# A change to a kernel

A Trainium2 kernel in raw Bass. Each change is traced through the code before it is run; then its result is given, and at the end why.

## The inputs

From the reference program:

~~~python
kernel_name = 'mk_macaron_d1_jaxref_r8_d026f2'
~~~

The reference program's inputs, by name, type and shape:

~~~text
L0_attn_x: float32 [16, 256, 128]
L0_attn_Wq: float32 [128, 128]
L0_attn_Wk: float32 [128, 128]
L0_attn_Wv: float32 [128, 128]
L0_attn_Wo: float32 [128, 128]
L0_ffn_ln1_scale: float32 [128]
L0_ffn_ln1_shift: float32 [128]
L0_ffn_wq: float32 [128, 128]
L0_ffn_wk: float32 [128, 128]
L0_ffn_wv: float32 [128, 128]
L0_ffn_wo: float32 [128, 128]
L0_ffn_bo: float32 [128]
L0_ffn_ln2_scale: float32 [128]
L0_ffn_ln2_shift: float32 [128]
L0_ffn_gate_w: float32 [128, 8]
L0_ffn_w1: float32 [8, 128, 256]
L0_ffn_w2: float32 [8, 128, 256]
L0_ffn_w3: float32 [8, 256, 128]
~~~

## The kernel

This version passes the check below. Parts that the changes do not touch are left out, as marked.

~~~python
from contextlib import ExitStack
import concourse.bass as bass
from concourse import mybir
F32 = mybir.dt.float32
F16 = mybir.dt.float16
BF16 = mybir.dt.bfloat16
U32 = mybir.dt.uint32
ALU = mybir.AluOpType
ACT = mybir.ActivationFunctionType
AX = mybir.AxisListType
P = 128
B = 16
T = 2
NT = B * T
H = 16
HD = P // H
G = 4
S = G
GH = H // G
LOADS = 16 * 5
VC = 2 * HD + 1
E = 8
HID = 256
# ... lines 24 to 29 stand in the diff
        self.eng, self.sem, self.base, self.n = eng, sem, base, 0
    def link(self, ins):
        ins.then_inc(self.sem, 1)
        self.n += 1
        self.eng.wait_ge(self.sem, self.base + self.n)
    def end(self, n):
        assert self.n == n, (self.n, n)
def tile_at(array, b):
    return array[:, b, :, :]
def build(nc, x, Wq, Wk, Wv, Wo, ln1_s, ln1_b, wq, wk, wv, wo, bo, ln2_s, ln2_b, gate_w, w1, w2, w3, out):
    ctx = ExitStack()
    def sb(name, shape, dt=F32):
        return ctx.enter_context(nc.sbuf_tensor(name, shape, dt))
    with ctx:
        x_all = sb("x_all", [P, B, T, P])
        yb = sb("yb", [P, T, P])
        y2 = sb("y2", [P, T, P])
        h2t_all = sb("h2t_all", [P, NT, P])
        gates = sb("gates", [P, NT, E])
        route = sb("route", [P, NT, E])
        top = sb("top", [P, NT, 8])
        topi = sb("topi", [P, NT, 8], U32)
        topf = sb("topf", [P, NT, 2])
        prob = sb("prob", [P, NT, 3])
        onehot = sb("onehot", [P, NT, E])
# ... lines 55 to 63 left out
        ident16 = sb("ident16", [P, P], F16)
        identb = sb("identb", [P, P], BF16)
        maskb = sb("maskb", [P, GH, P], BF16)
        sel = sb("sel", [P, 2, 2, G, 4, 4, HD], F16)
        iota_e = sb("iota_e", [P, E])
        half = sb("half", [P, NT])
        st = sb("st", [P, NT, 6])
        mv = sb("mv", [P, NT, 2])
        rs = sb("rs", [P, 6, NT])
        st2 = sb("st2", [P, T, 6])
        mv2 = sb("mv2", [P, T, 2])
# ... lines 75 to 83 stand in the diff
        kst = sb("kst", [P, G, T * P], F16)
        qst = sb("qst", [P, G, GH, T * P], F16)
        v_hl = sb("v_hl", [P, T, H, VC], F16)
        negm = sb("negm", [P, 2, T, GH], F16)
        pf = sb("pf", [P, 2, 3, GH, P])
        p_hi = sb("p_hi", [P, 2, 3, GH, P], F16)
        p_lo = sb("p_lo", [P, 2, 3, GH, P], F16)
        pv_sb = sb("pv_sb", [P, T, H, VC])
        rden = sb("rden", [P, T, H])
        num = sb("num", [P, T, H, HD])
        cx = sb("cx", [P, T, P])
# ... lines 95 to 100 stand in the diff
        banks_n = ctx.enter_context(nc.psum_tensor("banks_n", [P, 3, 512], F32))
        banks_t = ctx.enter_context(nc.psum_tensor("banks_t", [P, 3, 512], F32))
        bank_pv = ctx.enter_context(nc.psum_tensor("bank_pv", [P, 512], F32))
        mx = ctx.enter_context(nc.psum_tensor("bank_mx", [P, 512], F32))
# ... lines 105 to 116 stand in the diff
                       **sems(n, of_soft if soft else of_linear)) for n, soft in enumerate((True, False, True))]
# ... lines 118 to 125 stand in the diff
        order = ["b1", "b3", "b6", "b8"]
        def fill_no(ph, b, name):
            per = 4 if ph["soft"] else 2
            return b * per + order.index(name)
        @block.tensor
        def _(pe):
            def fill(ph, b, name):
                if not (isinstance(b, int) and b == 0 and name == "b1"):
                    pe.wait_ge(ph["emptied"], fill_no(ph, b, name))
            def front_turn(ph, b):
                pe.wait_ge(ph["xn_in"], b + 1)
                for t in range(T):
                    ins = nc.tensor.transpose(psum[0][:, t * P:(t + 1) * P], xn[:, t, :], ident[:, :])
                ins.then_inc(ph["turn_done"], 1)
            def front_v(ph, b):
                pe.wait_ge(ph["ht_in"], b + 1)
                if not (isinstance(b, int) and b == 0):
                    pe.wait_ge(ph["v_out"], b)
                for t in range(T):
                    ins = nc.tensor.matmul(psum[1][:, t * P:(t + 1) * P], ht[:, t * P:(t + 1) * P], w_v[ph["w"]][:, :],
                                           start=(t == 0), stop=True, skip_group_check=True)
# ... lines 147 to 187 stand in the diff
                for t in range(T):
                    ins = nc.tensor.transpose(mx[:, t * P:(t + 1) * P], cx[:, t, :], ident[:, :])
                ins.then_inc(ph["filled"], 1)
            def back_wo(ph, b):
                fill(ph, b, "b3")
                for t in range(T):
                    ins = nc.tensor.matmul(mx[:, t * P:(t + 1) * P], cxt[:, t * P:(t + 1) * P], w_o[ph["w"]][:, :],
                                           start=(t == 0), stop=True, skip_group_check=True)
# ... lines 196 to 202 left out
            def back_gate(ph, b):
                fill(ph, b, "b8")
                for t in range(T):
                    ins = nc.tensor.matmul(mx[:, t * E:(t + 1) * E], h2t[:, t * P:(t + 1) * P], gw[:, :],
                                           start=(t == 0), stop=True, skip_group_check=True)
                ins.then_inc(ph["filled"], 1)
# ... lines 209 to 215 stand in the diff
                for j in range(GH):
                    for c, (tq, tk) in enumerate(((0, 0), (1, 1), (1, 0))):
                        ins = nc.tensor.matmul(banks_n[:, c, j * P:(j + 1) * P], qst[:, g, j, tq * P:(tq + 1) * P],
                                               kst[:, g, tk * P:(tk + 1) * P],
                                               start=(c == 2 and j == 0), stop=True, skip_group_check=True)
                ins.then_inc(ph["scored"], 1)
            def turned(ph, b, g):
# ... lines 223 to 229 stand in the diff
                if not (isinstance(b, int) and b == 0 and g < free):
                    pe.wait_ge(ph["exped"], b * S + g + 1 - free)
                for c, (tk, tq) in enumerate(((0, 0), (1, 1), (0, 1))):
                    ins = nc.tensor.matmul(banks[:, c, :], kst[:, g, tk * P:(tk + 1) * P],
                                           qst[:, g, :, tq * P:(tq + 1) * P],
                                           start=True, stop=not ph["soft"], skip_group_check=True)
                    for j in range(GH if ph["soft"] else 0):
                        ins = nc.tensor.matmul(banks_t[:, c, j * P:(j + 1) * P],
                                               negm[:, g % 2, tq, j:j + 1].to_broadcast([P, P]), ident16[:, :],
# ... lines 239 to 245 stand in the diff
                for j in range(GH):
                    h = GH * g + j
                    for tq, blocks in enumerate((((0, 0),), ((0, 2), (1, 1)))):
                        o = (tq * (H // 2) + h % (H // 2)) * VC
                        todo = [(src, tk, c) for tk, c in blocks for src in (p_hi, p_lo)]
                        for i, (src, tk, c) in enumerate(todo):
                            ins = nc.tensor.matmul(bank_pv[:, o:o + VC], src[:, g % 2, c, j, :],
                                                   v_hl[:, tk, h, :], start=(i == 0), stop=(i == len(todo) - 1),
                                                   skip_group_check=True)
                ins.then_inc(ph["pv_done"], 1)
            def next_natural(ph, b, g, last):
                if ph["soft"] and g + 1 < S:
                    natural(ph, b, g + 1)
                elif ph["soft"] and not last:
                    natural(ph, b + 1, 0)
            def iteration(ph, b, place=2, last=False):
                for g in range(S):
                    next_natural(ph, b, g, last)
# ... lines 264 to 267 left out
                    turned(ph, b, g)
# ... lines 269 to 295 left out
            def experts(m):
                K = E * HC
                def down(c, k):
                    e, hc = divmod(k, HC)
                    pe.wait_ge(m["hid_in"], c * K + k + 1)
                    if hc == 0 and not (isinstance(c, int) and c == 0 and e < 2):
                        pe.wait_ge(m["added"], c * E + e - 1)
                    for t in range(CH):
                        ins = nc.tensor.matmul(psum[4 + e % 2][:, t * P:(t + 1) * P],
                                               hid[:, k % 2, t * P:(t + 1) * P], w3s[:, e, hc, :],
                                               start=(hc == 0 and t == 0), stop=(hc == HC - 1), skip_group_check=True)
                    ins.then_inc(m["down_done"], 1)
                def chunk(c, first=False):
                    for k in range(K):
                        e, hc = divmod(k, HC)
                        if not (first and k < 2):
                            pe.wait_ge(m["hid_in"], c * K + k - 1)
                        for w in range(2):
                            ins = nc.tensor.matmul(psum[2 * (k % 2) + w][:, :], w12[:, e, w, hc * P:(hc + 1) * P],
# ... lines 315 to 319 left out
                        elif not first:
                            down(c - 1, K - 1)
                chunk(0, first=True)
                with pe.Fori(1, NT // CH) as c:
                    chunk(c)
                down(NT // CH - 1, K - 1)
            pe.wait_ge(w_in, weights_in)
            pe.wait_ge(consts, 1)
            for n, ph in enumerate(phases):
# ... lines 329 to 364 stand in the diff
                if ph["soft"]:
                    if not (isinstance(b, int) and b == 0 and g < 2):
                        sc.wait_ge(ph["p_lo_in"], b * S + g - 1)
                    nc.scalar.activation(pf[:, g % 2, :, :, :].rearrange(flat),
                                         banks_t[:, :, :].rearrange("p a b -> p (a b)"), ACT.Exp,
                                         scale=HD ** -0.5).then_inc(ph["exped"], 1)
                else:
                    if not (isinstance(b, int) and b == 0 and g < 2):
                        sc.wait_ge(ph["pv_done"], b * S + g - 1)
                    nc.scalar.copy(p_hi[:, g % 2, :, :, :].rearrange(flat),
                                   (banks_t if g % 2 else banks_n)[:, :, :].rearrange("p a b -> p (a b)")).then_inc(ph["p_hi_in"], 1)
            def p_high(ph, b, g):
                if not ph["soft"]:
                    return
                sc.wait_ge(ph["masked"], b * S + g + 1)
                if not (isinstance(b, int) and b == 0 and g < 2):
                    sc.wait_ge(ph["pv_done"], b * S + g - 1)
                flat = "p a b c -> p (a b c)"
                nc.scalar.copy(p_hi[:, g % 2, :, :, :].rearrange(flat), pf[:, g % 2, :, :, :].rearrange(flat))\
                    .then_inc(ph["p_hi_in"], 1)
            def pv_read(ph, b, hf):
                sc.wait_ge(ph["pv_done"], b * S + 2 * (hf + 1))
                nc.scalar.copy(pv_sb[:, :, hf * 8:(hf + 1) * 8, :],
                               bank_pv[:, 0:T * 8 * VC].rearrange("p (t h d) -> p t h d", t=T, h=8))\
                    .then_inc(ph["pv_out"], 1)
            def ctx_turned(ph, b):
                sc.wait_ge(ph["filled"], fill_no(ph, b, "b1") + 1)
                nc.scalar.copy(cxt[:, :], mx[:, 0:T * P]).then_inc(ph["emptied"], 1)
            def h2_turned(ph, b):
                sc.wait_ge(ph["filled"], fill_no(ph, b, "b6") + 1)
# ... lines 395 to 398 left out
            def gates_out(ph, b):
                sc.wait_ge(ph["filled"], fill_no(ph, b, "b8") + 1)
# ... lines 401 to 419 left out
            def attention(ph):
# ... lines 421 to 425 left out
                p_high(ph, B - 1, S - 1)
# ... lines 427 to 434 left out
            def experts(m):
                K = E * HC
                sc.wait_ge(m["route_in"], 1)
                nc.scalar.activation(prob[:, :, 0], prob[:, :, 0], ACT.Exp).then_inc(m["e_in"], 1)
                def chunk(c, first=False):
                    for k in range(K):
                        sc.wait_ge(m["up_done"], c * K + k + 1)
                        if not (first and k < 2):
                            sc.wait_ge(m["hid_in"], c * K + k - 1)
                        nc.scalar.activation(act_s[:, k % 2, :], psum[2 * (k % 2)][:, :], ACT.Silu)\
                            .then_inc(m["silu_in"], 1)
                chunk(0, first=True)
                with sc.Fori(1, NT // CH) as c:
                    chunk(c)
            sc.wait_ge(w_in, weights_in)
            for n, ph in enumerate(phases):
                attention(ph)
                if ph["soft"]:
# ... lines 453 to 467 stand in the diff
                for t in range(T):
                    ins = nc.vector.tensor_scalar(xn[:, t, :], x_all[:, b, t, :], of(mv[:, :, 0], t),
                                                  of(rs[:, 5 if ph["soft"] else 1, :], t), ALU.subtract, ALU.mult)
                ins.then_inc(ph["xn_in"], 1)
            def back_y(ph, b):
                def of(array, t):
                    return array[:, bass.ds(T * b + t, 1)]
                for t in range(T):
                    ins = nc.vector.tensor_scalar(yb[:, t, :], x_all[:, b, t, :], of(mv[:, :, 0], t),
                                                  of(rs[:, 1, :], t), ALU.subtract, ALU.mult)
                ins.then_inc(ph["y_in"], 1)
            def front_ht(ph, b):
                ve.wait_ge(ph["turn_done"], b + 1)
                if ph["soft"]:
                    nc.vector.tensor_scalar(ht[:, :], psum[0][:, 0:T * P], ln[:, 0:1], ln[:, 1:2], ALU.mult, ALU.add)\
                        .then_inc(ph["ht_in"], 1)
                else:
                    nc.vector.tensor_copy(ht[:, :], psum[0][:, 0:T * P]).then_inc(ph["ht_in"], 1)
# ... lines 486 to 536 stand in the diff
                ve.wait_ge(ph["scored"], b * S + g + 1)
                nc.vector.tensor_reduce(negm[:, g % 2, 0, :], banks_n[:, 0, :].rearrange("p (h k) -> p h k", h=GH),
                                        AX.X, ALU.max, negate=True)
                nc.vector.tensor_reduce(negm[:, g % 2, 1, :],
                                        banks_n[:, 1:3, :].rearrange("p c (h k) -> p h c k", h=GH),
                                        AX.XY, ALU.max, negate=True).then_inc(ph["negm_in"], 1)
            def p_low(ph, b, g):
                ve.wait_ge(ph["p_hi_in"], b * S + g + 1)
                flat = "p a b c -> p (a b c)"
                lo, hi = p_lo[:, g % 2, :, :, :].rearrange(flat), p_hi[:, g % 2, :, :, :].rearrange(flat)
                if ph["soft"]:
                    nc.vector.tensor_tensor(lo, pf[:, g % 2, :, :, :].rearrange(flat), hi, ALU.subtract)\
                        .then_inc(ph["p_lo_in"], 1)
                else:
                    nc.vector.tensor_tensor(lo, (banks_t if g % 2 else banks_n)[:, :, :].rearrange("p a b -> p (a b)"), hi, ALU.subtract)\
                        .then_inc(ph["exped"], 1)
            def back_context(ph, b):
                c = Chain(ve, ph["cv_back"], b * ph["back_links"])
                ve.wait_ge(ph["pv_out"], 2 * b + 2)
                if ph["soft"]:
                    c.link(nc.vector.tensor_tensor(num[:, :, :, :], pv_sb[:, :, :, 0:HD], pv_sb[:, :, :, HD + 1:VC],
                                                   ALU.add))
                    c.link(nc.vector.reciprocal(rden[:, :, :], pv_sb[:, :, :, HD]))
                else:
                    c.link(nc.vector.tensor_scalar(rden[:, :, :], pv_sb[:, :, :, HD], 1e-6, None, ALU.max))
                    nc.vector.tensor_tensor(num[:, :, :, :], pv_sb[:, :, :, 0:HD], pv_sb[:, :, :, HD + 1:VC], ALU.add)
                    c.link(nc.vector.reciprocal(rden[:, :, :], rden[:, :, :]))
# ... lines 564 to 566 left out
            def back_add(ph, b):
                ve.wait_ge(ph["filled"], fill_no(ph, b, "b3") + 1)
                src = mx[:, 0:T * P].rearrange("p (t d) -> p t d", t=T)
# ... lines 570 to 575 left out
                ve.wait_ge(ph["y_bias"], b + 1)
                nc.vector.tensor_tensor(y2[:, :, :], src, yb[:, :, :], ALU.add).then_inc(ph["emptied"], 1)
                ve.wait_ge(ph["emptied"], fill_no(ph, b, "b3") + 1)
# ... lines 579 to 583 left out
                nc.vector.scalar_tensor_tensor(x_all[:, b, :, :], y2[:, :, :], 0.5, x_all[:, b, :, :],
                                               ALU.mult, ALU.add).then_inc(ph["x_in"], 1)
                c.end(ph["back_links"])
            def back_norm(ph, b):
                ve.wait_ge(ph["rstd2"], b + 1)
# ... lines 589 to 630 left out
            def experts(ph, m):
                c = Chain(ve, m["chain"], 0)
                ve.wait_ge(ph["emptied"], fill_no(ph, B - 1, "b8") + 1)
                ve.wait_ge(ph["x_in"], B)
# ... lines 635 to 643 left out
                ve.wait_ge(m["e_in"], 1)
# ... lines 645 to 653 left out
                c.link(nc.vector.tensor_tensor(route[:, :, :], route[:, :, :], onehot[:, :, :], ALU.add))
                K = E * HC
                def product(cc, k):
                    ve.wait_ge(m["silu_in"], cc * K + k + 1)
                    if not (isinstance(cc, int) and cc == 0 and k < 2):
                        ve.wait_ge(m["down_done"], cc * K + k - 1)
                    nc.vector.tensor_tensor(hid[:, k % 2, :], psum[2 * (k % 2) + 1][:, :], act_s[:, k % 2, :],
                                            ALU.mult).then_inc(m["hid_in"], 1)
                def add(cc, e):
                    ve.wait_ge(m["down_done"], cc * K + HC * (e + 1))
                    if not (isinstance(cc, int) and cc == 0 and e == 0):
                        ve.wait_ge(m["added"], cc * E + e)
                    for t in range(CH):
                        y = x_all[:, :, :, :].rearrange("p b t d -> p (b t) d")[:, bass.ds(cc * CH + t, 1), :]\
                            .rearrange("p a d -> p (a d)")
                        r = route[:, bass.ds(cc * CH + t, 1), e:e + 1].rearrange("p a b -> p (a b)")
                        ins = nc.vector.scalar_tensor_tensor(y, psum[4 + e % 2][:, t * P:(t + 1) * P], r, y,
                                                             ALU.mult, ALU.add)
                    ins.then_inc(m["added"], 1)
                def chunk(cc, first=False):
                    for k in range(K):
                        product(cc, k)
                        if k >= 2 and k % 2 == 0:
                            add(cc, k // 2 - 1)
                        if k == 0 and not first:
                            add(cc - 1, E - 1)
                chunk(0, first=True)
                with ve.Fori(1, NT // CH) as cc:
# ... lines 682 to 688 stand in the diff
                attention(ph)
                if not ph["soft"]:
                    ve.wait_ge(ph["emptied"], fill_no(ph, B - 1, "b3") + 1)
                if ph["soft"]:
                    experts(ph, mixtures[n // 2])
        @block.gpsimd
        def _(gp):
            pools = sem("pools")
            c = Chain(gp, pools, 0)
            def diag(t, fill=1.0):
                c.link(nc.gpsimd.memset(t, 0.0))
                c.link(nc.gpsimd.affine_select(out=t, in_=t, pattern=[[-1, P]], compare_op=ALU.not_equal, fill=fill,
# ... lines 701 to 704 left out
            c.link(nc.gpsimd.memset(maskb[:, :, :], 0.0))
            c.link(nc.gpsimd.affine_select(out=maskb[:, :, :], in_=maskb[:, :, :], pattern=[[0, GH], [-1, P]],
                                           compare_op=ALU.is_ge, fill=BIG, base=0, channel_multiplier=1))
            c.link(nc.gpsimd.memset(sel[:, :, :, :, :, :, :], 0.0))
            for k, rows in enumerate((((0, 1), (2,)), ((0, 2), (1,)))):
                for part, blocks in enumerate(rows):
                    for r in blocks:
                        at = sel[:, k, part, :, :, r, :]
# ... lines 713 to 736 stand in the diff
                                        ALU.add).then_inc(ph["y_bias"], 1)
            def back_rstd(ph, b):
                c = Chain(gp, ph["cp_back"], b)
                gp.wait_ge(ph["stats2"], b + 1)
                apart(gp)
                c.link(nc.gpsimd.tensor_scalar(rs2[:, 0, :], mv2[:, :, 1], EPS, None, ALU.add))
                nc.gpsimd.tensor_tensor(rs2[:, 1, :], rs2[:, 0, :], half[:, 0:T], ALU.pow).then_inc(ph["rstd2"], 1)
            def causal(ph, b, g):
                def select(src):
                    at = src[:, g % 2, 0:2, :, :].rearrange("p a b c -> p (a b c)")
                    return nc.gpsimd.affine_select(out=at, in_=at, pattern=[[0, 2 * GH], [1, P]],
                                                   compare_op=ALU.is_ge, fill=0.0, base=0, channel_multiplier=-1)
                gp.wait_ge(ph["exped"], b * S + g + 1)
                apart(gp)
                if ph["soft"]:
                    select(pf).then_inc(ph["masked"], 1)
                else:
                    select(p_hi)
                    select(p_lo).then_inc(ph["p_lo_in"], 1)
            def iteration(ph, b, place=2):
                for g in range(S):
                    causal(ph, b, g)
                    if ph["soft"] and g == 0 and place > 1:
                        back_rstd(ph, b - 2)
# ... lines 761 to 767 stand in the diff
                    iteration(ph, b)
                if ph["soft"]:
                    back_rstd(ph, B - 2)
                    back_bias(ph, B - 1)
                    back_rstd(ph, B - 1)
            gp.wait_ge(w_in, weights_in)
            for ph in phases:
# ... lines 775 to 781 stand in the diff
                    sy.dma_start(dst, src).then_inc(w_in, 16)
                    n += 1
            for k, src in enumerate((ln1_s, ln1_b, ln2_s, ln2_b)):
                sy.dma_start(ln[:, k:k + 1], src.rearrange("(p a) -> p a", a=1)).then_inc(w_in, 16)
                n += 1
            sy.dma_start(bo_b[:, :], bo.unsqueeze(0).to_broadcast([P, P])).then_inc(w_in, 16)
            sy.dma_start(gw[:, :], gate_w).then_inc(w_in, 16)
            n += 2
# ... lines 790 to 838 stand in the diff
            sy.wait_ge(mixtures[1]["added"], NT // CH * E)
            sy.dma_start(out.rearrange("b (t p) d -> p b t d", p=P), x_all[:, :, :, :]).then_inc(outs, 16)
            sy.wait_ge(outs, 16)
_INS = ["L0_attn_x", "L0_attn_Wq", "L0_attn_Wk", "L0_attn_Wv", "L0_attn_Wo", "L0_ffn_ln1_scale", "L0_ffn_ln1_shift",
        "L0_ffn_wq", "L0_ffn_wk", "L0_ffn_wv", "L0_ffn_wo", "L0_ffn_bo", "L0_ffn_ln2_scale", "L0_ffn_ln2_shift",
# ... lines 844 to 859 left out
~~~

## The check

Each version is built for the chip and then run in the instruction-level simulator with its race detector on. The run must end, and the outputs must be finite and agree with the reference within bounds. A version can fail by a data race, a semaphore race, a deadlock, NaN or inf, wrong values, a read of memory that it has not written, or a refusal by the build. The simulator fills memory that was never written with NaN and refuses most reads of bytes that still belong to an earlier tile. The race detector takes semaphore waits and drains, with what follows from them, as order. Queue order serves between TensorE's matmuls and transposes, except in the row-tile case below; on another engine it does not order a compute instruction's write after an earlier compute instruction's read, whatever the distance. It also counts as data races, when nothing orders them, two engines on one PSUM bank and 32-partition quadrant, reads included; two matmuls from different row tiles of one tiling mode into one bank and quadrant; and two Pool instructions in which different Q7 cores both read or both write the same 16 partitions, the cores being counted from each operand's start partition. A wait on an engine's compute instruction covers its earlier compute instructions. Most reads of SBUF or PSUM bytes last written under another tensor's name are refused, padding included.

## Change 1, to the kernel above

~~~diff
--- before.py
+++ after.py
@@ -24,6 +24,7 @@
 HC = HID // P
 CH = 4
 EPS = 1e-5
+STATS = (range(0, 6), range(6, NT))
 BIG = -1e30
 class Chain:
     def __init__(self, eng, sem, base):
@@ -75,9 +76,6 @@
         rs2 = sb("rs2", [P, 2, T])
         xn = sb("xn", [P, T, P])
         ht = sb("ht", [P, T * P])
-        qk_f = sb("qk_f", [P, 2, T * P])
-        qk_hi = sb("qk_hi", [P, 2, T * P], F16)
-        qk_lo = sb("qk_lo", [P, 2, T * P], F16)
         q_all = sb("q_all", [P, B, G, T * P], F16)
         k_all = sb("k_all", [P, B, G, T * P], F16)
         v_all = sb("v_all", [P, B, T, H, VC], F16)
@@ -95,6 +93,10 @@
         cxt = sb("cxt", [P, T * P])
         n2 = sb("n2", [P, T, P])
         h2t = sb("h2t", [P, T * P])
+        qk_hi, qk_lo = [a[:, :, :, :, :].rearrange("p a b c d -> p (a b c d)")[:, 0:2 * 2 * T * P]
+                        .rearrange("p (n k m) -> p n k m", n=2, k=2) for a in (p_hi, p_lo)]
+        qk_f = pf[:, :, :, :, :].rearrange("p a b c d -> p (a b c d)")[:, 0:2 * T * P]\
+            .rearrange("p (k m) -> p k m", k=2)
         spare = pf[:, :, :, :, :].rearrange("p a b c d -> p (a b c d)")
         act_s = spare[:, 0:2 * CH * P].rearrange("p (a b) -> p a b", a=2)
         hid = spare[:, 2 * CH * P:4 * CH * P].rearrange("p (a b) -> p a b", a=2)
@@ -105,12 +107,13 @@
         psum = [banks_n[:, n, :] for n in range(3)] + [banks_t[:, n, :] for n in range(3)]
         def sem(name):
             return ctx.enter_context(nc.semaphore(name))
-        x_in, w_in, consts, outs, passed = sem("x_in"), sem("w_in"), sem("consts"), sem("outs"), sem("passed")
-        weights_in = 16 * 22
+        x_in, w_in, consts, outs, passed = [sem("tokens_in_0"), sem("tokens_in_1")], sem("w_in"), sem("consts"), sem("outs"), sem("passed")
+        w_moe = sem("w_moe")
+        weights_in, moe_in = 16 * 14, 16 * 8
         def sems(n, names):
             return {name: sem(f"{name}_{n}") for name in names.split()}
         both = ("filled emptied stats rstd xn_in hi_in v_hi turned exped p_hi_in p_lo_in pv_done pv_out cx_in cv_back "
-                "cp_front ht_in v_done qk_done v_out qk_out spread_done q_out k_out turn_done ")
+                "cp_front ht_in v_done qk_done v_out qk_out spread_done act_spread dve_spread turn_done ")
         of_soft = both + "y_in y_bias scored negm_in masked stats2 rstd2 n2_in cp_back x_in h2_in"
         of_linear = both + "neg_in exp_in full_in"
         phases = [dict(soft=soft, w=0 if soft else 1, back_links=4 if soft else 2,
@@ -118,8 +121,8 @@
         mixtures = [dict(**sems(f"m{n}", "up_done silu_in hid_in down_done added route_in chain e_in"))
                     for n in range(2)]
         for n, ph in enumerate(phases):
-            ph["qk_loaded"] = [sem(f"qk_loaded_{n}_{g}") for g in range(G)]
-            ph["v_loaded"] = [sem(f"v_loaded_{n}_{g}") for g in range(G)]
+            ph["qk_loaded"] = [sem(f"qk_loaded_{n}_{hf}") for hf in range(2)]
+            ph["v_loaded"] = [sem(f"v_loaded_{n}_{hf}") for hf in range(2)]
         block = ctx.enter_context(nc.Block())
         def apart(eng):
             eng.sem_inc(passed, 1)
@@ -147,41 +150,46 @@
                 ins.then_inc(ph["v_done"], 1)
             def front_qk(ph, b):
                 if not (isinstance(b, int) and b == 0):
-                    pe.wait_ge(ph["qk_out"], b)
+                    pe.wait_ge(ph["qk_out" if ph["soft"] else "full_in"], b)
                 for k in range(2):
                     ins = nc.tensor.matmul(psum[2][:, k * 256:(k + 1) * 256], w_qk[ph["w"]][:, k, :], ht[:, :],
                                            start=(k == 0), stop=True, skip_group_check=True)
                 ins.then_inc(ph["qk_done"], 1)
-            def front_spread(ph, b):
+            def front_spread(ph, b, buf):
                 pe.wait_ge(ph["qk_out"], b + 1)
-                for k, out_sem in enumerate(("q_out", "k_out")):
-                    if not (isinstance(b, int) and b == 0):
-                        pe.wait_ge(ph[out_sem], b * 2)
+                for k in range(2):
                     for g in range(G):
-                        bank = (psum[3:] + [bank_pv])[2 * k + g // 2]
+                        n = 2 * k + g // 2
+                        if g % 2 == 0 and n in (0, 3) and not (isinstance(b, int) and b == 0):
+                            if n == 0:
+                                pe.wait_ge(ph["act_spread"], b * 3)
+                            else:
+                                pe.wait_ge(ph["dve_spread"], b)
+                        bank = (psum[3:] + [bank_pv])[n]
                         for part, src in enumerate((qk_hi, qk_lo)):
                             ins = nc.tensor.matmul(bank[:, g % 2 * 256:(g % 2 + 1) * 256],
                                                    sel[:, k, part, g, :, :, :].rearrange("p a b c -> p (a b c)"),
-                                                   src[:, k, :], start=(g % 2 == 0 and part == 0), stop=(part == 1),
-                                                   skip_group_check=True)
+                                                   src[:, buf, k, :], start=(g % 2 == 0 and part == 0),
+                                                   stop=(part == 1), skip_group_check=True)
                         if g % 2:
                             ins.then_inc(ph["spread_done"], 1)
+            def front_step(ph, b, buf, first=False, last=False):
+                front_v(ph, b)
+                front_qk(ph, b)
+                if not last:
+                    front_turn(ph, b + 1)
+                if not first:
+                    front_spread(ph, b - 1, 1 - buf)
             def front(ph):
                 front_turn(ph, 0)
-                front_v(ph, 0)
-                front_qk(ph, 0)
-                front_turn(ph, 1)
-                with pe.Fori(1, B - 1) as b:
-                    front_v(ph, b)
-                    front_spread(ph, b - 1)
-                    front_qk(ph, b)
-                    front_turn(ph, b + 1)
-                front_v(ph, B - 1)
-                front_spread(ph, B - 2)
-                front_qk(ph, B - 1)
-                front_spread(ph, B - 1)
-                pe.wait_ge(ph["q_out"], 2 * B)
-                pe.wait_ge(ph["k_out"], 2 * B)
+                front_step(ph, 0, 0, first=True)
+                with pe.Fori(1, B - 1, 2) as b:
+                    front_step(ph, b, 1)
+                    front_step(ph, b + 1, 0)
+                front_step(ph, B - 1, 1, last=True)
+                front_spread(ph, B - 1, 1)
+                pe.wait_ge(ph["act_spread"], 3 * B)
+                pe.wait_ge(ph["dve_spread"], B)
             def back_turn(ph, b):
                 pe.wait_ge(ph["cx_in"], b + 1)
                 fill(ph, b, "b1")
@@ -209,7 +217,7 @@
             def natural(ph, b, g):
                 if not (isinstance(b, int) and b == 0 and g == 0):
                     pe.wait_ge(ph["negm_in"], b * S + g)
-                pe.wait_ge(ph["qk_loaded"][g], LOADS * (b + 1))
+                pe.wait_ge(ph["qk_loaded"][g // 2], LOADS * (b + 1))
                 for c in range(2):
                     nc.tensor.matmul(banks_n[:, c, :], identb[:, :], maskb[:, :, :].rearrange("p a b -> p (a b)"),
                                      start=True, stop=False, skip_group_check=True)
@@ -223,7 +231,7 @@
                 if ph["soft"]:
                     pe.wait_ge(ph["negm_in"], b * S + g + 1)
                 else:
-                    pe.wait_ge(ph["qk_loaded"][g], LOADS * (b + 1))
+                    pe.wait_ge(ph["qk_loaded"][g // 2], LOADS * (b + 1))
                 banks, free = (banks_t, 1) if ph["soft"] or g % 2 else (banks_n, 2)
                 if not ph["soft"]:
                     free = 2
@@ -239,7 +247,7 @@
                                                start=False, stop=True, skip_group_check=True)
                 ins.then_inc(ph["turned"], 1)
             def values(ph, b, g):
-                pe.wait_ge(ph["v_loaded"][g], 16 * (b + 1))
+                pe.wait_ge(ph["v_loaded"][g // 2], 16 * (b + 1))
                 pe.wait_ge(ph["p_lo_in"], b * S + g + 1)
                 if g % 2 == 0 and not (isinstance(b, int) and b == 0 and g == 0):
                     pe.wait_ge(ph["pv_out"], 2 * b + g // 2)
@@ -329,36 +337,43 @@
                 attention(ph)
                 if ph["soft"]:
                     pe.wait_ge(ph["h2_in"], B)
+                    pe.wait_ge(w_moe, moe_in)
                     experts(mixtures[n // 2])
         @block.scalar
         def _(sc):
-            def spread_q(ph, b):
-                for n in range(2):
+            def spread_out(ph, b):
+                for n, (dst, half_of) in enumerate(((q_all, 0), (q_all, 1), (k_all, 0))):
                     sc.wait_ge(ph["spread_done"], 4 * b + n + 1)
-                    nc.scalar.copy(q_all[:, b, 2 * n:2 * n + 2, :].rearrange("p a b -> p (a b)"), psum[3 + n][:, :])\
-                        .then_inc(ph["q_out"], 1)
-            def qk_high(ph, b):
-                if ph["soft"]:
-                    sc.wait_ge(ph["qk_done"], b + 1)
-                    nc.scalar.copy(qk_hi[:, :, :].rearrange("p a b -> p (a b)"), psum[2][:, :])\
-                        .then_inc(ph["hi_in"], 1)
+                    nc.scalar.copy(dst[:, b, 2 * half_of:2 * half_of + 2, :].rearrange("p a b -> p (a b)"),
+                                   psum[3 + n][:, :]).then_inc(ph["act_spread"], 1)
+            def qk_high(ph, b, buf):
+                sc.wait_ge(ph["qk_done"], b + 1)
+                hi = qk_hi[:, buf, :, :].rearrange("p a b -> p (a b)")
+                if ph["soft"]:
+                    nc.scalar.copy(hi, psum[2][:, :]).then_inc(ph["hi_in"], 1)
                 else:
-                    sc.wait_ge(ph["neg_in"], b + 1)
-                    nc.scalar.activation(qk_f[:, :, :], qk_f[:, :, :], ACT.Exp).then_inc(ph["exp_in"], 1)
+                    if not (isinstance(b, int) and b == 0):
+                        sc.wait_ge(ph["qk_out"], b)
+                    nc.scalar.activation(qk_f[:, :, :].rearrange("p a b -> p (a b)"), psum[2][:, :], ACT.Exp)\
+                        .then_inc(ph["exp_in"], 1)
                     sc.wait_ge(ph["full_in"], b + 1)
-                    nc.scalar.copy(qk_hi[:, :, :], qk_f[:, :, :]).then_inc(ph["hi_in"], 1)
+                    nc.scalar.copy(hi, qk_f[:, :, :].rearrange("p a b -> p (a b)")).then_inc(ph["hi_in"], 1)
             def v_high(ph, b):
                 sc.wait_ge(ph["v_done"], b + 1)
                 nc.scalar.copy(v_all[:, b, :, :, 0:HD], psum[1][:, 0:T * P].rearrange("p (t h d) -> p t h d", t=T, h=H))\
                     .then_inc(ph["v_hi"], 1)
+            def front_step(ph, b, buf, first=False):
+                v_high(ph, b)
+                qk_high(ph, b, buf)
+                if not first:
+                    spread_out(ph, b - 1)
             def front(ph):
-                v_high(ph, 0)
-                qk_high(ph, 0)
-                with sc.Fori(1, B) as b:
-                    v_high(ph, b)
-                    spread_q(ph, b - 1)
-                    qk_high(ph, b)
-                spread_q(ph, B - 1)
+                front_step(ph, 0, 0, first=True)
+                with sc.Fori(1, B - 1, 2) as b:
+                    front_step(ph, b, 1)
+                    front_step(ph, b + 1, 0)
+                front_step(ph, B - 1, 1)
+                spread_out(ph, B - 1)
             def exps(ph, b, g):
                 sc.wait_ge(ph["turned"], b * S + g + 1)
                 flat = "p a b c -> p (a b c)"
@@ -453,15 +468,14 @@
                     experts(mixtures[n // 2])
         @block.vector
         def _(ve):
-            def front_stats(ph):
-                for n in range(NT):
+            def front_stats(ph, part):
+                for n in STATS[part]:
                     ins = nc.vector.bn_stats(st[:, n, :], x_all[:, n // T, n % T, :])
                 ins.then_inc(ph["stats"], 1)
-                ve.wait_ge(ph["stats"], 1)
-                for n in range(NT):
+                ve.wait_ge(ph["stats"], 2 * part + 1)
+                for n in STATS[part]:
                     ins = nc.vector.bn_aggr(mv[:, n, :], st[:, n, :])
                 ins.then_inc(ph["stats"], 1)
-                ve.wait_ge(ph["rstd"], 1)
             def front_norm(ph, b):
                 def of(array, t):
                     return array[:, bass.ds(T * b + t, 1)]
@@ -486,51 +500,57 @@
             def qk_elu(ph, b):
                 if ph["soft"]:
                     return
-                flat = "p a b -> p (a b)"
-                ve.wait_ge(ph["qk_done"], b + 1)
-                nc.vector.tensor_scalar(qk_f[:, :, :].rearrange(flat), psum[2][:, :], 0.0, None, ALU.min)\
-                    .then_inc(ph["neg_in"], 1)
+                flat = qk_f[:, :, :].rearrange("p a b -> p (a b)")
                 ve.wait_ge(ph["exp_in"], b + 1)
-                nc.vector.scalar_tensor_tensor(qk_f[:, :, :].rearrange(flat), psum[2][:, :], 0.0,
-                                               qk_f[:, :, :].rearrange(flat), ALU.max, ALU.add)\
+                nc.vector.tensor_scalar(flat, flat, 1.0, None, ALU.min).then_inc(ph["neg_in"], 1)
+                ve.wait_ge(ph["neg_in"], b + 1)
+                nc.vector.scalar_tensor_tensor(flat, psum[2][:, :], 0.0, flat, ALU.max, ALU.add)\
                     .then_inc(ph["full_in"], 1)
-            def qk_low(ph, b):
-                flat = "p a b -> p (a b)"
+            def qk_low(ph, b, buf):
                 ve.wait_ge(ph["hi_in"], b + 1)
-                nc.vector.tensor_tensor(qk_lo[:, :, :].rearrange(flat),
-                                        psum[2][:, :] if ph["soft"] else qk_f[:, :, :].rearrange(flat),
-                                        qk_hi[:, :, :].rearrange(flat), ALU.subtract).then_inc(ph["qk_out"], 1)
-            def spread_k(ph, b):
-                for n, bank in enumerate((psum[5], bank_pv)):
-                    ve.wait_ge(ph["spread_done"], 4 * b + n + 3)
-                    nc.vector.tensor_copy(k_all[:, b, 2 * n:2 * n + 2, :].rearrange("p a b -> p (a b)"), bank[:, :])\
-                        .then_inc(ph["k_out"], 1)
+                nc.vector.tensor_tensor(qk_lo[:, buf, :, :].rearrange("p a b -> p (a b)"),
+                                        psum[2][:, :] if ph["soft"] else qk_f[:, :, :].rearrange("p a b -> p (a b)"),
+                                        qk_hi[:, buf, :, :].rearrange("p a b -> p (a b)"), ALU.subtract)\
+                    .then_inc(ph["qk_out"], 1)
+            def spread_out(ph, b):
+                ve.wait_ge(ph["spread_done"], 4 * b + 4)
+                nc.vector.tensor_copy(k_all[:, b, 2:4, :].rearrange("p a b -> p (a b)"), bank_pv[:, :])\
+                    .then_inc(ph["dve_spread"], 1)
             def v_low(ph, b):
                 ve.wait_ge(ph["v_hi"], b + 1)
                 nc.vector.tensor_tensor(v_all[:, b, :, :, HD + 1:VC],
                                         psum[1][:, 0:T * P].rearrange("p (t h d) -> p t h d", t=T, h=H),
                                         v_all[:, b, :, :, 0:HD], ALU.subtract).then_inc(ph["v_out"], 1)
+            def front_step(ph, b, buf, first=False, last=False, before_last=False):
+                v_low(ph, b)
+                if not last:
+                    front_ht(ph, b + 1)
+                if not (last or before_last):
+                    front_norm(ph, b + 2)
+                qk_elu(ph, b)
+                qk_low(ph, b, buf)
+                if not first:
+                    spread_out(ph, b - 1)
             def front(ph):
-                front_stats(ph)
+                if ph is phases[0]:
+                    ve.wait_ge(x_in[0], 16)
+                front_stats(ph, 0)
+                ve.wait_ge(ph["rstd"], 1)
                 front_norm(ph, 0)
                 front_ht(ph, 0)
                 front_norm(ph, 1)
-                v_low(ph, 0)
-                qk_elu(ph, 0)
-                qk_low(ph, 0)
-                front_ht(ph, 1)
-                with ve.Fori(1, B - 1) as b:
-                    front_norm(ph, b + 1)
-                    v_low(ph, b)
-                    qk_elu(ph, b)
-                    qk_low(ph, b)
-                    front_ht(ph, b + 1)
-                    spread_k(ph, b - 1)
-                v_low(ph, B - 1)
-                qk_elu(ph, B - 1)
-                qk_low(ph, B - 1)
-                spread_k(ph, B - 2)
-                spread_k(ph, B - 1)
+                front_step(ph, 0, 0, first=True)
+                if ph is phases[0]:
+                    ve.wait_ge(x_in[1], 16)
+                front_stats(ph, 1)
+                ve.wait_ge(ph["rstd"], 2)
+                with ve.Fori(1, B - 3, 2) as b:
+                    front_step(ph, b, 1)
+                    front_step(ph, b + 1, 0)
+                front_step(ph, B - 3, 1)
+                front_step(ph, B - 2, 0, before_last=True)
+                front_step(ph, B - 1, 1, last=True)
+                spread_out(ph, B - 1)
             def maxima(ph, b, g):
                 if not ph["soft"]:
                     return
@@ -682,7 +702,6 @@
                     chunk(cc)
                 add(NT // CH - 1, E - 1)
                 ve.wait_ge(m["added"], NT // CH * E)
-            ve.wait_ge(x_in, 16)
             ve.wait_ge(w_in, weights_in)
             ve.wait_ge(consts, 1)
             for n, ph in enumerate(phases):
@@ -713,24 +732,25 @@
                         c.link(nc.gpsimd.affine_select(out=at, in_=at, pattern=[[-32, G], [-8, 4], [-1, HD]],
                                                        compare_op=ALU.not_equal, fill=1.0, base=0,
                                                        channel_multiplier=1))
-            c.link(nc.gpsimd.memset(v_all[:, :, :, :, :].rearrange("p a b c d -> p (a b c d)"), 1.0))
+            c.link(nc.gpsimd.memset(v_all[:, :, :, :, HD:HD + 1].rearrange("p a b c d -> p (a b c) d"), 1.0))
             c.link(nc.gpsimd.memset(qst[:, :, :, :].rearrange("p a b c -> p (a b c)"), 0.0))
             c.link(nc.gpsimd.memset(half[:, :], -0.5))
             nc.gpsimd.iota(iota_e[:, :], pattern=[[1, E]], base=0, channel_multiplier=0,
                            allow_small_or_imprecise_dtypes=True).then_inc(consts, 1)
-            def front_rstd(ph):
-                c = Chain(gp, ph["cp_front"], 0)
-                gp.wait_ge(ph["stats"], 2)
-                c.link(nc.gpsimd.tensor_scalar(rs[:, 0, :], mv[:, :, 1], EPS, None, ALU.add))
+            def front_rstd(ph, part):
+                s = slice(STATS[part][0], STATS[part][-1] + 1)
+                c = Chain(gp, ph["cp_front"], part * (6 if ph["soft"] else 1))
+                gp.wait_ge(ph["stats"], 2 * part + 2)
+                c.link(nc.gpsimd.tensor_scalar(rs[:, 0, s], mv[:, s, 1], EPS, None, ALU.add))
                 if not ph["soft"]:
-                    nc.gpsimd.tensor_tensor(rs[:, 1, :], rs[:, 0, :], half[:, :], ALU.pow).then_inc(ph["rstd"], 1)
+                    nc.gpsimd.tensor_tensor(rs[:, 1, s], rs[:, 0, s], half[:, s], ALU.pow).then_inc(ph["rstd"], 1)
                     return
-                c.link(nc.gpsimd.tensor_tensor(rs[:, 1, :], rs[:, 0, :], half[:, :], ALU.pow))
-                c.link(nc.gpsimd.tensor_tensor(rs[:, 2, :], mv[:, :, 1], rs[:, 1, :], ALU.mult))
-                c.link(nc.gpsimd.tensor_tensor(rs[:, 2, :], rs[:, 2, :], rs[:, 1, :], ALU.mult))
-                c.link(nc.gpsimd.tensor_scalar(rs[:, 3, :], rs[:, 2, :], EPS, None, ALU.add))
-                c.link(nc.gpsimd.tensor_tensor(rs[:, 4, :], rs[:, 3, :], half[:, :], ALU.pow))
-                nc.gpsimd.tensor_tensor(rs[:, 5, :], rs[:, 4, :], rs[:, 1, :], ALU.mult).then_inc(ph["rstd"], 1)
+                c.link(nc.gpsimd.tensor_tensor(rs[:, 1, s], rs[:, 0, s], half[:, s], ALU.pow))
+                c.link(nc.gpsimd.tensor_tensor(rs[:, 2, s], mv[:, s, 1], rs[:, 1, s], ALU.mult))
+                c.link(nc.gpsimd.tensor_tensor(rs[:, 2, s], rs[:, 2, s], rs[:, 1, s], ALU.mult))
+                c.link(nc.gpsimd.tensor_scalar(rs[:, 3, s], rs[:, 2, s], EPS, None, ALU.add))
+                c.link(nc.gpsimd.tensor_tensor(rs[:, 4, s], rs[:, 3, s], half[:, s], ALU.pow))
+                nc.gpsimd.tensor_tensor(rs[:, 5, s], rs[:, 4, s], rs[:, 1, s], ALU.mult).then_inc(ph["rstd"], 1)
             def back_bias(ph, b):
                 gp.wait_ge(ph["y_in"], b + 1)
                 nc.gpsimd.tensor_tensor(yb[:, :, :], yb[:, :, :], bo_b[:, :].unsqueeze(1).to_broadcast([P, T, P]),
@@ -761,7 +781,8 @@
                     if ph["soft"] and g == 1 and place > 0:
                         back_bias(ph, b - 1)
             def attention(ph):
-                front_rstd(ph)
+                front_rstd(ph, 0)
+                front_rstd(ph, 1)
                 iteration(ph, 0, place=0)
                 iteration(ph, 1, place=1)
                 with gp.Fori(2, B) as b:
@@ -775,7 +796,8 @@
                 attention(ph)
         @block.sync
         def _(sy):
-            sy.dma_start(x_all[:, :, :, :], x.rearrange("b (t p) d -> p b t d", p=P)).then_inc(x_in, 16)
+            for n, bs in enumerate((slice(0, STATS[0][-1] // T + 1), slice(STATS[0][-1] // T + 1, B))):
+                sy.dma_start(x_all[:, bs, :, :], x.rearrange("b (t p) d -> p b t d", p=P)[:, bs]).then_inc(x_in[n], 16)
             n = 0
             for k, (q_, k_, v_, o_) in enumerate(((wq, wk, wv, wo), (Wq, Wk, Wv, Wo))):
                 for dst, src in ((w_qk[k][:, 0, :], q_), (w_qk[k][:, 1, :], k_), (w_v[k][:, :], v_), (w_o[k][:, :], o_)):
@@ -790,49 +812,44 @@
             for e0 in (0, 4):
                 for k, src in enumerate((w1, w2)):
                     sy.dma_start(w12[:, e0:e0 + 4, k, :], src[e0:e0 + 4].rearrange("e d h -> d e h"))\
-                        .then_inc(w_in, 16)
-                    n += 1
+                        .then_inc(w_moe, 16)
             for c in range(HC):
                 for e0 in (0, 4):
                     sy.dma_start(w3s[:, e0:e0 + 4, c, :],
-                                 w3[e0:e0 + 4, c * P:(c + 1) * P, :].rearrange("e h d -> h e d")).then_inc(w_in, 16)
-                    n += 1
+                                 w3[e0:e0 + 4, c * P:(c + 1) * P, :].rearrange("e h d -> h e d")).then_inc(w_moe, 16)
             assert n * 16 == weights_in, n
-            def load_qk(ph, b, g):
+            def load_qk(ph, b, hf):
+                gs = slice(2 * hf, 2 * hf + 2)
                 for j in range(GH):
                     rows = slice(32 * j, 32 * (j + 1))
-                    sy.dma_start(qst[rows, g, j, :], q_all[rows, b, g, :]).then_inc(ph["qk_loaded"][g], 16)
-                sy.dma_start(kst[:, g, :], k_all[:, b, g, :]).then_inc(ph["qk_loaded"][g], 16)
-            def load_v(ph, b, g):
-                heads = slice(GH * g, GH * (g + 1))
-                sy.dma_start(v_hl[:, :, heads, :], v_all[:, b, :, heads, :]).then_inc(ph["v_loaded"][g], 16)
-            def next_v(ph, b, g):
-                sy.wait_ge(ph["pv_done"], b * S + g + 1)
-                load_v(ph, b + 1, g)
-            def next_qk(ph, b, g):
-                sy.wait_ge(ph["turned"], b * S + g + 1)
-                load_qk(ph, b + 1, g)
+                    sy.dma_start(qst[rows, gs, j, :], q_all[rows, b, gs, :]).then_inc(ph["qk_loaded"][hf], 16)
+                sy.dma_start(kst[:, gs, :], k_all[:, b, gs, :]).then_inc(ph["qk_loaded"][hf], 16)
+            def load_v(ph, b, hf):
+                heads = slice(8 * hf, 8 * (hf + 1))
+                sy.dma_start(v_hl[:, :, heads, :], v_all[:, b, :, heads, :]).then_inc(ph["v_loaded"][hf], 16)
+            def next_v(ph, b, hf):
+                sy.wait_ge(ph["pv_done"], b * S + 2 * hf + 2)
+                load_v(ph, b + 1, hf)
+            def next_qk(ph, b, hf):
+                sy.wait_ge(ph["turned"], b * S + 2 * hf + 2)
+                load_qk(ph, b + 1, hf)
             def attention(ph):
-                sy.wait_ge(ph["q_out"], 2 * B)
-                sy.wait_ge(ph["k_out"], 2 * B)
+                sy.wait_ge(ph["act_spread"], 3 * B)
+                sy.wait_ge(ph["dve_spread"], B)
                 sy.wait_ge(ph["v_out"], B)
-                for g in range(G):
-                    load_qk(ph, 0, g)
-                for g in range(G):
-                    load_v(ph, 0, g)
-                for g in range(S):
-                    next_qk(ph, 0, g)
-                    if g >= 2:
-                        next_v(ph, 0, g - 2)
+                for hf in range(2):
+                    load_qk(ph, 0, hf)
+                for hf in range(2):
+                    load_v(ph, 0, hf)
+                next_qk(ph, 0, 0)
+                next_qk(ph, 0, 1)
+                next_v(ph, 0, 0)
                 with sy.Fori(1, B - 1) as b:
-                    for g in range(S):
-                        next_qk(ph, b, g)
-                        if g < 2:
-                            next_v(ph, b - 1, g + 2)
-                        else:
-                            next_v(ph, b, g - 2)
-                for g in range(2):
-                    next_v(ph, B - 2, g + 2)
+                    next_qk(ph, b, 0)
+                    next_v(ph, b - 1, 1)
+                    next_qk(ph, b, 1)
+                    next_v(ph, b, 0)
+                next_v(ph, B - 2, 1)
             sy.wait_ge(consts, 1)
             for ph in phases:
                 attention(ph)
~~~

### Trace

1. Hunks in order.
- `STATS` splits NT=32 into tiles 0..5 and 6..31.
- `qk_f/qk_hi/qk_lo` stop being tensors; they become views of `pf/p_hi/p_lo`, with hi/lo in two buffers.
- Semaphores: `x_in` becomes a pair, `w_moe` is new, `act_spread/dve_spread` replace `q_out/k_out`; `qk_loaded/v_loaded` become one per half.
- PE front: order v, qk, turn(b+1), spread(b-1), two trips per loop pass; the attention waits use `g // 2`; a `w_moe` wait comes before experts.
- ACT: takes three spread banks, and a direct Exp of PSUM. DVE: stats in two parts, elu by min 1, one spread bank.
- Pool: memset only of column HD of `v_all`, rstd in two parts.
- SP: x in two DMAs, MoE weights on `w_moe`, loads by halves.

2. View sizes. `p_hi` holds 2*3*4*128 = 3072 elements per partition; `[:, 0:2*2*T*P]` is 1024, split n=2, k=2, m=256. `qk_f` takes 512 of 3072 floats. The views keep the names of `p_hi`, `p_lo`, `pf`, so no foreign-name read arises, and SBUF use falls.

3. Constants. `weights_in` 14: eight projection loads, four ln, `bo_b`, `gw` make 14, as the assert demands. MoE: 2*2 for w12 and HC=2 times 2 for w3s make 8, and `moe_in` is 16*8. The printed readers of w12 and w3s are PE experts, after `pe.wait_ge(w_moe, moe_in)`.

4. Are the x halves read before they arrive? `STATS[0][-1]//T+1` = 3, so batches 0..2 ride on `x_in[0]`. DVE waits for it, then takes stats of tiles 0..5. `front_norm` 0, 1 and, inside step 0, 2 use tiles 0..5 only. `x_in[1]` is waited for before part 1, and norm(3) comes after `rstd` 2. The access that could have gone wrong, norm(2), ends exactly at tile 5.

5. Counts of stats. Part 0 brings `stats` to 1, waits 1, brings 2. Part 1 brings 3, waits `2*1+1` = 3, brings 4. Pool waits 2 and 4. The soft Pool chain has six links (rs0, rs1, rs2 twice, rs3, rs4), matching base `part * 6`; the linear one has one. Pool part 1 touches tiles 6..31 while DVE reads 0..5: disjoint. Rewriting `mv` in a later phase follows a DVE wait on its own `stats`, covering its older reads.

6. Loop trips and buffers. PE and ACT: step 0 buf 0; Fori(1,15,2) gives pairs (1,2)...(13,14) with bufs 1, 0; step 15 buf 1. DVE: Fori(1,13,2) covers 1..12, then 13, 14, 15 with bufs 1, 0, 1. `front_norm(b + 2)` reaches 14 in step 12, 15 in step 13, and none after. The spread takes `1 - buf` for b-1: step 1 reads buf 0, the last reads buf 1. All agree.

7. Can `qk_hi[buf]` be overwritten while spread(b-2) still reads it? ACT's `spread_out(b-2)` waits only for 4(b-2)+3, so bank n=3's matmuls are not covered by that wait. But `qk_high(b)` waits `qk_done` b+1, and PE issues qk(b) in step b, after spread(b-2) in step b-1. The Trainium skill's TensorE page says matmuls start and complete in program order, so that wait covers the reads. `qk_low(b)` waits `hi_in`, hence the same. DVE's read of `qk_hi[buf]` for b-2 is covered by PE's wait on `qk_out` b (soft) or `full_in` b (linear), both later on DVE.

8. PSUM of the front. psum[1]: `v_out` b before v(b), ACT's read being ordered before DVE's by `v_hi`. psum[2]: soft waits `qk_out`; linear waits `full_in`, whose instruction is the last PSUM reader, since linear `qk_low` reads `qk_f`. ACT's Exp precedes DVE's read through `exp_in`. psum[0]: turn(b+1) follows front_v(b)'s wait on `ht_in` b+1. `ht` is rewritten after `turn_done` b+2, which follows qk(b) on PE.

9. Spread banks. n=0 waits `act_spread` 3b, covering all three ACT copies of b-1; n=3 waits `dve_spread` b. For b=14: 42 and 14. In pass b=1 the loop's spread(0) waits 0, which is harmless for this phase; the previous phase's readers of banks_t and bank_pv are ordered by `qk_out` <- `hi_in` on ACT, after its exps and pv reads. In a bank, `start` only at g even, part 0, clears bits; the second half's first matmul then overwrites, and part 1 adds.

10. Linear elu. Exp(psum) goes into `qk_f`, then min with 1, then max(x,0) plus it: x<0 gives exp x, x>=0 gives x+1, the same function as before. `qk_f` is rewritten at b only after `qk_out` b; DVE's in-place steps are separated by `neg_in`; ACT's copy waits `full_in`. One operand is PSUM, the other SBUF, so the DVE operand rule holds.

11. Aliases across phases. Do old readers of `p_hi`, `p_lo`, `pf` finish? Phase n+1's first `qk_done` comes after every earlier PE matmul, including values and experts, and after `ht_in` from DVE, which covers DVE's earlier reads of `pf`, `act_s` and `p_hi`. Pool's selects were met through `p_lo_in` or `masked`. Inside a phase, `exps` waits `turned`, after PE's spread reads; its PE front end waits `act_spread` 3B and `dve_spread` B.

12. Deadlock in the front? DVE step b wants turn(b+1); PE issues it after qk(b), which needs `qk_out` b or `full_in` b from step b-1, and `xn_in` b+2 from norm(b+1), also step b-1. ACT step b needs qk(b), and in linear `full_in` b+1 from DVE's elu, which comes after that ht. spread_out(b-1) on both needs spread(b-1), whose waits point at step b-1. Every wait points backward.

13. Halves. Per half, four qst DMAs and one kst make 5*16 = LOADS. `load_qk(b+1,0)` waits `turned` 4b+2, `(b+1,1)` waits 4b+4; the natural matmuls of those groups precede turned on PE. natural(b+1,0), issued before turned(b,3), needs only 4b+2. `load_v(b+1,hf)` waits `pv_done` 4b+2hf+2, covering both groups and eight heads.

14. SP order: middle trip b waits turned 4b+2, pv 4b, turned 4b+4, pv 4b+2. The old queue also waited turned 4b+2 ahead of pv 4b+... and 4b+4 ahead of pv 4b+2. Correction: the old pv wait after turned 4b+2 was 4b, the same value. values(b,2) needs the load behind pv 4b, issued after turned(b,1), earlier than turned(b,2). The last, `next_v(B-2,1)`, supplies values(15,2). PE's placing of `values` is left out, but these old pairs bind no tighter now.

15. `v_all`: column HD is set once by Pool; columns 0:HD by ACT, HD+1:VC by DVE for every b before SP's `v_out` B wait. That wait covers ACT through `v_hi`. SP's `consts` wait covers the memset. The merged (a b c) has a uniform step of 17, so the view is legal.

16. Weighing: no fault found. The riskiest new access is the double-buffered `qk_hi` write over bank n=3's unfinished reads, closed by `sc.wait_ge(ph["qk_done"], b + 1)`. The remaining doubt lies in `Fori` with a step and in lines left out. The forecast is a pass.

Verdict before the run: it passes the check (chance of passing: 85 in 100).

### Result

The version passed the check.

## Why change 1 passed

A near version failed with a data race:

~~~text
RaceCondition: Single-core race (core 0)
READ(rs) without proper synchronization with prior op WRITE(rs) which is Pool instruction #32, but this READ is only synchronized with Pool instructions through #31.
Prior Instruction I-7600 :  PL TensorScalarPtr wait:S[stats_0]>=4 out=[dt.float32@rs_set+6:[[192, 128], [1, 26]]] in=[dt.float32@mv_set+13:[[64, 128], [2, 26]], 0.00001] op0=AluOpType.add reverse0=False op1=AluOpType.bypass reverse1=False apply_transpose=False is_tensor_scalar_addr=False is_scalar_tensor_tensor=False is_tensor_tensor_scan=False negate_second_output=False  update:S[cp_front_0]++1
[cut]
~~~

From that version to this one:

~~~diff
--- before.py
+++ after.py
@@ -740,5 +740,5 @@
             def front_rstd(ph, part):
                 s = slice(STATS[part][0], STATS[part][-1] + 1)
-                c = Chain(gp, ph["cp_front"], part * (5 if ph["soft"] else 1))
+                c = Chain(gp, ph["cp_front"], part * (6 if ph["soft"] else 1))
                 gp.wait_ge(ph["stats"], 2 * part + 2)
                 c.link(nc.gpsimd.tensor_scalar(rs[:, 0, s], mv[:, s, 1], EPS, None, ALU.add))
~~~

The place that the near version broke is the split of `front_rstd`. Each part now makes its own `Chain` on the same semaphore, so part 1 must start from the count that part 0 leaves. The soft branch makes six `c.link` calls (into rs 0, 1, 2, 2, 3 and 4); its last instruction increments `rstd` instead. Hence `part * (6 if ph["soft"] else 1)`: part 1's first link waits for 7, which only its own add can supply.

With 5, that wait is for 6, already met by part 0, and each later link also waits one short. The near version's message names as prior write Pool instruction #32, `wait:S[stats_0]>=4`, `rs_set+6`, 26 elements, incrementing `cp_front_0`: part 1's add into `rs[:, 0, s]`. The reader is not named; likely it is the next `ALU.pow`, which reads that row.

The deciding rule comes from the check, with the message applying it: semaphore waits make order, and on Pool issue order alone did not order this read after that write. The Trainium skill's GPSIMD page asks for a wait where a different Q7 core wrote the partitions; harm from the near version on a chip is not run.

The trace in hindsight. The forecast was right. Step 5 decided it: it counted six links against base `part * 6`, the very number that the near version got wrong, though step 16 ranked the `qk_hi` reuse as riskier. Step 14 depended partly on PE's placing of `values`, which is left out, and step 16 left open `Fori` with a step and the unseen lines; the pass settles these for the simulator only.

To carry over. When a semaphore-chained sequence is split into parts that run again on the same semaphore, count the links in each branch and check that the later part's base equals the count the earlier part leaves. A base one too small lets every wait pass one instruction early.
